# A change to a kernel

A Trainium2 kernel in raw Bass. Each change is traced through the code before it is run; then its result is given, and at the end why.

## The inputs

From the reference program:

~~~python
kernel_name = 'mk_macaron_d1_jaxref_r8_70c780'
~~~

The reference program's inputs, by name, type and shape:

~~~text
L0_attn_x: float32 [4, 1024, 128]
L0_attn_Wq: float32 [128, 128]
L0_attn_bq: float32 [128]
L0_attn_Wk: float32 [128, 128]
L0_attn_bk: float32 [128]
L0_attn_Wv: float32 [128, 128]
L0_attn_bv: float32 [128]
L0_attn_Wp: float32 [128, 128]
L0_attn_bp: float32 [128]
L0_ffn_wqkv: float32 [2, 128, 1536]
L0_ffn_q_scale: float32 [2, 64]
L0_ffn_k_scale: float32 [2, 64]
L0_ffn_wo: float32 [2, 512, 128]
L0_ffn_ln_g: float32 [2, 128]
L0_ffn_ln_b: float32 [2, 128]
L0_ffn_w1: float32 [2, 128, 682]
L0_ffn_b1: float32 [2, 682]
L0_ffn_w2: float32 [2, 341, 128]
L0_ffn_b2: float32 [2, 128]
~~~

## The kernel

This version passes the check below. Parts that the changes do not touch are left out, as marked.

~~~python
from contextlib import ExitStack
import numpy as np
import concourse.bass as bass
from concourse import mybir
FP32 = mybir.dt.float32
BF16 = mybir.dt.bfloat16
ALU = mybir.AluOpType
ACT = mybir.ActivationFunctionType
AX = mybir.AxisListType
P = 128
B, T, C = 4, 1024, 128
NT = T // P
LAYERS = 2
FH, FD, WIN = 8, 64, 64
PAIRS = FH // 2
INNER = FH * FD
HID = int(C * 4 * 2 / 3)
CH = 3
HC = -(-HID // CH)
QK_SCALE = 8.0
H, DH = 16, 8
QUADS = H // 4
PARTS = 3
# ... lines 24 to 32 left out
MROWS = 4 * DH
MASKED = -1e30
def rotary_tables():
    half = np.arange(0, FD, 2, dtype=np.float32)
# ... lines 37 to 42 left out
    scale = (base[None, :].astype(np.float64) ** power[:, None]).astype(np.float32)
    scale = np.concatenate([scale, scale], axis=-1)
    cos, sin = np.cos(freqs), np.sin(freqs)
    sign = np.concatenate([-np.ones(FD // 2), np.ones(FD // 2)]).astype(np.float32)
    out = np.empty((2, T, 2, FD), np.float32)
    out[0, :, 0] = cos * scale * np.float32(QK_SCALE)
    out[1, :, 0] = sin * scale * sign * np.float32(QK_SCALE)
# ... lines 50 to 58 stand in the diff
    c[:, C_CENTRE:C_CENTRE + P] = np.eye(P) - 1.0 / P
    i, j = np.arange(WIN)[:, None], np.arange(WIN)[None]
    causal, back = j <= i, i <= j
    rows = np.empty((2, 2, WIN, P), np.float32)
# ... lines 63 to 72 stand in the diff
        self.used_semaphores = []
def semaphore(nc, m, ctx, name):
    handle = ctx.enter_context(nc.semaphore(name))
# ... lines 76 to 87 left out
class LayerNorm:
    def __init__(self, nc, m, ctx, name, dst):
        self.nc, self.m, self.dst = nc, m, dst
        self.sq, self.log_var, self.rstd = (
            ctx.enter_context(nc.sbuf_tensor(f"{name}_{n}", [P, 2, 512], FP32)) for n in ("sq", "log_var", "rstd"))
# ... lines 93 to 110 left out
    def scalar(self, act):
        nc, m, N = self.nc, self.m, B * T // 512
        nc.scalar.preload_act_table_set("natural_log_exp_and_others")
        for n in range(N + 1):
# ... lines 115 to 119 left out
            if n >= 1:
                k = n - 1
                act.wait_ge(self.varred, k + 1)
                nc.scalar.activation(self.log_var[:, k % 2, :], m.bank[4 + k % 2][:, :], ACT.Ln,
                                     bias=m.eps[:, :]).then_inc(self.logged, 1)
# ... lines 125 to 127 left out
                nc.scalar.activation(self.rstd[:, k % 2, :], self.log_var[:, k % 2, :], ACT.Exp,
                                     scale=-0.5).then_inc(self.rstd_ready, 1)
# ... lines 130 to 148 left out
def setup_phase(nc, m, a, dst, binary, small_in, aw_in):
    ctx = ExitStack()
    with ctx:
        def sb(name, shape, dt=FP32):
            return ctx.enter_context(nc.sbuf_tensor(name, shape, dt))
        def sem(name):
            return semaphore(nc, m, ctx, name)
        x_rows = sb("su_x_rows", [P, B * NT, C])
        consts = sb("su_consts", [P, C_END])
# ... lines 158 to 162 left out
        zeroed = sem("su_zeroed")
# ... lines 164 to 173 left out
        ready = sem("su_ready")
# ... lines 175 to 224 left out
        def _(act):
            for q, name in enumerate(("L0_ffn_q_scale", "L0_ffn_k_scale")):
                rows = a[name].rearrange("(a l) d -> a l d", a=1)
# ... lines 228 to 232 left out
            act.dma_start(base[:, :, :, :, :], a["rot"].rearrange("a p t q d -> p a t q d")).then_inc(t_in, 16)
# ... lines 234 to 236 left out
        @block.vector
        def _(dve):
            dve.wait_ge(c_in, 16)
# ... lines 240 to 248 stand in the diff
            dve.wait_ge(aw_in, 16 * 4)
            nc.vector.tensor_reduce(total[:, :], w[:, :, :], AX.X, ALU.add, apply_absolute_value=True)
            nc.vector.tensor_scalar(positive[:, :, :], w[:, :, :], 0.0, None, ALU.is_gt).then_inc(summed, 1)
# ... lines 252 to 302 left out
def ffn_phase(nc, m, name):
    ctx = ExitStack()
    with ctx:
        def sb(n, shape, dt=FP32):
            return ctx.enter_context(nc.sbuf_tensor(f"{name}_{n}", shape, dt))
        def sem(n):
            return semaphore(nc, m, ctx, f"{name}_{n}")
        hT = sb("hT", [P, B, P])
        rot = [sb(f"rot{b}", [P, 2 * INNER]) for b in range(B)]
        rot2 = [sb(f"rot2{i}", [P, 2 * INNER]) for i in range(2)]
        sq = [sb(f"sq{i}", [P, 2 * INNER]) for i in range(2)]
        ss = sb("ss", [P, B, 2 * FH])
# ... lines 315 to 328 stand in the diff
        x1 = sb("x1", [P, B, P + 1])
        h2 = sb("h2", [P, B, P])
        hn = sb("hn", [P, B * P])
        u = sb("u", [HC, CH, B * P])
        zeroed, ht_staged, x1_zero, x1_before = (
            sem(s) for s in ("zeroed", "ht_staged", "x1_zero", "x1_before"))
# ... lines 335 to 349 stand in the diff
        block = ctx.enter_context(nc.Block())
        qk_pair = m.psum[:, 0:2, :]
        def pair(b):
            return m.psum[:, 2 + 2 * (b % 2):4 + 2 * (b % 2), :]
# ... lines 354 to 357 left out
        class Tile:
# ... lines 359 to 361 left out
            def cur(self, b):
                return self.it * B + (B + b + 1)
            def prev(self, b):
                return self.it * B + (b + 1)
            def now(self):
                return self.it + 2
            def before(self):
                return self.it + 1
            def chunk(self, k):
                return self.it * CH + (k + 1)
            def copied(self, copies=1):
                return self.it * (16 * copies) + 16 * copies
        def tile(it):
            return Tile(it // NT, it % NT, it)
        def turns(engine, turn, before_layer=None):
            turn(None, None, tile(0))
            turn(tile(0), None, tile(1))
            for l in range(LAYERS):
# ... lines 380 to 382 left out
                with engine.Fori(0, NT - 2 if last else NT) as t:
                    def ahead(k):
                        it = t + (l * NT + k)
                        return Tile(l, t + k, it) if last else Tile(it // NT, it % NT, it)
                    turn(ahead(1), Tile(l, t, t + l * NT), ahead(2))
            turn(tile(LAYERS * NT - 1), tile(LAYERS * NT - 2), None)
# ... lines 389 to 399 stand in the diff
                for i in range(2):
                    last = nc.tensor.matmul(qk_pair[:, i, :], hT[:, b, :],
# ... lines 402 to 474 stand in the diff
                                 start=True, stop=True).then_inc(cen_ready, 1)
            def variance(f, n):
                if n:
                    pe.wait_ge(v_evicted, n.cur(B - 1))
                pe.wait_ge(csq_ready, f.now())
# ... lines 480 to 490 left out
            def project_down(f, alone=False):
                for k in range(CH):
                    if alone or k == 0:
                        pe.wait_ge(u_ready, f.chunk(k if alone else CH - 1))
                    last = nc.tensor.matmul(G_BANK[:, :], m.w_all[0:HC, f.l, 512 + 2 * CH * HC + k * P:512 + 2 * CH * HC + (k + 1) * P],
                                            u[:, k, :], start=k == 0, stop=k == CH - 1)
# ... lines 497 to 553 stand in the diff
            for b in range(B):
                act.sem_inc(vmix_done[b], 16)
            def squares(n, b):
                act.wait_ge(qk_ready, n.cur(b))
                act.wait_ge(ss_ready, n.cur(b) - 2)
# ... lines 559 to 565 stand in the diff
                act.wait_ge(vmix_done[b], n.copied())
                nc.scalar.activation(v_cur[b][:, :, 0:FD], V_BANK[:, :].rearrange("p (h d) -> p h d", h=FH),
                                     ACT.Copy).then_inc(v_evicted, 1)
            def norms(n, b):
# ... lines 570 to 587 stand in the diff
            def deviation(f):
                act.wait_ge(var_ready, f.now())
                nc.scalar.activation(hn[:, :], A_BANK[:, :], ACT.Ln, bias=m.eps[:, :]).then_inc(lv_ready, 1)
                act.wait_ge(lv_ready, f.now())
                nc.scalar.activation(hn[:, :], hn[:, :], ACT.Exp, scale=-0.5).then_inc(rstd_ready, 1)
            def gelu(f, k, alone=False):
# ... lines 594 to 659 stand in the diff
            nc.vector.memset(x1[:, :, :], 0.0).then_inc(x1_zero, 1)
            dve.sem_inc(out_done, NT)
            def before_layer(l):
                dve.wait_ge(out_done, l * NT + NT)
                dve.wait_ge(x1_zero, l + 1)
                nc.vector.memset(x1[:, :, P:P + 1], 0.0).then_inc(x1_zero, 1)
# ... lines 666 to 673 stand in the diff
                two = m.tab[:, bass.ds(n.l * (2 * NT) + n.t + NT, 1), :].rearrange("p a (q d) -> p (a q) d", q=2).unsqueeze(2).broadcast_to([P, 2, FH, FD])
                dst = rot2[b % 2][:, :].rearrange("p (q h d) -> p q h d", q=2, h=FH)
                for i in range(2):
                    last = nc.vector.tensor_tensor(dst[:, :, :, 32 * i:32 * i + 32], qk[:, :, :, 32 - 32 * i:64 - 32 * i],
# ... lines 678 to 705 stand in the diff
                out = pair(b)[:, :, 0:4 * (FD + 1)].rearrange("p a (h d) -> p a h d", h=4)
                nc.vector.reciprocal(rden[:, b, :].rearrange("p (a h) -> p a h", a=2), out[:, :, :, FD]).then_inc(rd_ready, 1)
                dve.wait_ge(rd_ready, n.cur(b))
                dve.wait_ge(ot_ready, n.cur(b) - 2)
                nc.vector.tensor_tensor(o[b % 2][:, :].rearrange("p (a h d) -> p a h d", a=2, h=4), out[:, :, :, 0:FD],
                                        rden[:, b, :].rearrange("p (a h) -> p a h", a=2).unsqueeze(3).broadcast_to([P, 2, 4, FD]),
                                        ALU.mult).then_inc(o_ready, 1)
            def add_attention(f):
                x_in = m.xs[:, f.l, :, bass.ds(f.t * P + 1, P)]
                dve.wait_ge(x1_zero, 1)
                dve.wait_ge(out_done, f.it + NT)
                nc.vector.tensor_copy(x1[:, :, 0:1], x1[:, :, P:P + 1]).then_inc(x1_before, 1)
                dve.wait_ge(x1_before, f.it + 1)
                dve.wait_ge(wo_ready, f.now())
                nc.vector.tensor_tensor(x1[:, :, 1:P + 1], G_BANK[:, :].rearrange("p (b t) -> p b t", b=B),
                                        x_in, ALU.add).then_inc(x1_done, 1)
                dve.wait_ge(x1_done, f.now())
                nc.vector.tensor_copy(h2[0:64, :, :], x1[0:64, :, 1:P + 1])
                nc.vector.tensor_copy(h2[64:128, :, :], x1[64:128, :, 0:P]).then_inc(h2_staged, 1)
# ... lines 725 to 732 left out
            def add_gated(f):
# ... lines 734 to 736 left out
                nc.vector.scalar_tensor_tensor(x_out, G_BANK[:, :].rearrange("p (b t) -> p b t", b=B), m.b2_all[:, f.l:f.l + 1],
                                               x1[:, :, 1:P + 1], ALU.add, ALU.add).then_inc(out_done, 1)
                if f.l == LAYERS - 1:
                    x = m.X[:, :].rearrange("p (b t) -> p b t", b=B)[:, :, bass.ds(f.t * P, P)]
                    dve.wait_ge(x1_zero, 1)
                    dve.wait_ge(out_done, f.it + NT + 1)
# ... lines 743 to 865 stand in the diff
        if isinstance(b, int):
            v = scratch[which, b:b + 1, :, :, 4 * j:4 * j + 4, :]
# ... lines 868 to 872 left out
    for i in range(PARTS):
        rows = slice(i * PARTS * DH, (i + 1) * PARTS * DH)
        sp.dma_start(K[rows, :, :].rearrange("p h t -> p (h t)"),
                     quad(1)[i * DH:(i + 1) * DH].unsqueeze(0).broadcast_to([PARTS, DH, 4 * T])).then_inc(done, 16)
def load_max_stacks(sp, scratch, Qm, Km, b, j, done):
    def head(which, h):
# ... lines 879 to 881 left out
    for h in range(4):
        group = slice(32 * h, 32 * h + 32)
        sp.dma_start(Qm[group, :], head(0, h).unsqueeze(0).broadcast_to([2, 2 * DH, T])).then_inc(done, 16)
        for i in range(2):
            half = slice(32 * h + 16 * i, 32 * h + 16 * i + 16)
            sp.dma_start(Km[half, :], head(1, h)[i * DH:(i + 1) * DH].unsqueeze(0).broadcast_to([2, DH, T])).then_inc(done, 16)
def project_phase(nc, m, a, stream, V, Y, Q, K, Qm, Km, scratch, binary):
    N = B * T // 512
    ctx = ExitStack()
    with ctx:
        def sb(n, shape, dt=FP32):
            return ctx.enter_context(nc.sbuf_tensor(f"prj_{n}", shape, dt))
        def sem(n):
            return semaphore(nc, m, ctx, f"prj_{n}")
# ... lines 896 to 899 left out
        def part(u, i):
# ... lines 901 to 906 left out
        qk_ready, part1, rest_ready, part2, part3, v_ready, v_done = (
            sem(s) for s in ("qk_ready", "part1", "rest_ready", "part2", "part3", "v_ready", "v_done"))
        stored = [[sem(f"stored{b}{i}") for i in range(2)] for b in range(B)]
        third_stored = [[sem(f"third_stored{b}{i}") for i in range(2)] for b in range(B)]
        stacks, zeroed = sem("stacks"), sem("zeroed")
# ... lines 912 to 1034 left out
        def sb(n, shape, dt=FP32):
            return ctx.enter_context(nc.sbuf_tensor(f"att_{n}", shape, dt))
        def sem(n):
            return semaphore(nc, m, ctx, f"att_{n}")
        vq = [sb(f"vq{s}", [P, NT, 4, DH + 1]) for s in range(SLOTS)]
        Qm, Km = Qm + [sb("Qm2", [P, T], BF16)], Km + [sb("Km2", [P, T], BF16)]
        probs = [sb(f"probs{r}", [P, 4, 512]) for r in range(2)]
        neg_half = sb("neg_half", [P, SLOTS, 32, 2])
        neg_max = sb("neg_max", [P, 2, 16])
# ... lines 1044 to 1132 left out
            def scores(q, u, e):
                qc, kt = u // NT, u % NT
                pe.wait_ge(e_done, q.pairs(u, e))
                for h in (2 * e, 2 * e + 1):
                    last = nc.tensor.matmul(e_slot(e)[:, h % 2, :], K[q.slot()][:, h, kt * P:(kt + 1) * P],
                                            Q[q.slot()][:, h, qc * 512:(qc + 1) * 512], start=True, stop=True)
                last.then_inc(e_filled, 1)
# ... lines 1140 to 1222 left out
            def stage(q, ahead):
                k = q.n + ahead
                src = V[:, bass.ds(k // QUADS * NT, NT), bass.ds(k % QUADS * 32, 32)].rearrange("p t (h d) -> p t h d", h=4)
                nc.vector.tensor_copy(vq[q.slot(ahead)][:, :, :, 0:DH], src).then_inc(v_staged, 1)
# ... lines 1227 to 1281 left out
        def sem(n):
            return semaphore(nc, m, ctx, f"outp_{n}")
# ... lines 1284 to 1316 left out
def store_phase(nc, m, a):
    ctx = ExitStack()
    with ctx:
        rows = ctx.enter_context(nc.sbuf_tensor("st_rows", [P, B * NT, C], FP32))
# ... lines 1321 to 1344 left out
def build(nc, a):
    ctx = ExitStack()
    with ctx:
        m = Memory()
        def sb(name, shape, dt=FP32):
            return ctx.enter_context(nc.sbuf_tensor(name, shape, dt))
        m.w_cols = 512 + 2 * CH * HC + CH * P
        m.psum = ctx.enter_context(nc.psum_tensor("psum", [P, 8, 512], FP32))
        m.bank = [m.psum[:, i, :] for i in range(8)]
# ... lines 1354 to 1359 left out
        m.tab = sb("tab", [P, LAYERS * 2 * NT, 2 * FD])
        m.ident = sb("ident", [P, P])
        m.centre = sb("centre", [P, P])
# ... lines 1363 to 1371 stand in the diff
            return m.xs[:, 0, n // 2, 1 + (n % 2) * 512:1 + (n % 2 + 1) * 512]
        small_in, aw_in = (ctx.enter_context(nc.semaphore(name)) for name in ("small_in", "aw_in"))
# ... lines 1374 to 1377 left out
        with ExitStack() as branch:
            m.att_w, m.att_bias, m.bv_row, V, Y = (
                branch.enter_context(nc.sbuf_tensor(name, shape, FP32)) for name, shape in (
# ... lines 1381 to 1414 left out
~~~

## The check

Each version is built for the chip and then run in the instruction-level simulator with its race detector on. The run must end, and the outputs must be finite and agree with the reference within bounds. A version can fail by a data race, a semaphore race, a deadlock, NaN or inf, wrong values, a read of memory that it has not written, or a refusal by the build. The simulator fills memory that was never written with NaN and refuses most reads of bytes that still belong to an earlier tile.

## Change 1, to the kernel above

~~~diff
--- before.py
+++ after.py
@@ -50,9 +50,8 @@
     out[0, :, 1] = cos / scale
     out[1, :, 1] = sin / scale * sign
     return np.ascontiguousarray(out.reshape(2, NT, P, 2, FD).transpose(0, 2, 1, 3, 4))
-C_ID, C_CENTRE, C_MASK_Q = 0, P, 2 * P
-C_MASK_K = C_MASK_Q + 4 * P
-C_END = C_MASK_K + 2 * WIN
+C_ID, C_CENTRE, C_MASK = 0, P, 2 * P
+C_END = C_MASK + 2 * P
 def constants():
     c = np.zeros((P, C_END), np.float32)
     c[:, C_ID:C_ID + P] = np.eye(P)
@@ -63,10 +62,7 @@
     for later in range(2):
         rows[later, 0] = np.concatenate([np.where(back & bool(later), 0, MASKED), np.where(causal, 0, MASKED)], axis=1)
         rows[later, 1] = np.concatenate([np.where(back, 0, MASKED), np.where(causal, 0, MASKED)], axis=1)
-    for head in range(2):
-        c[head * WIN:(head + 1) * WIN, C_MASK_Q:C_MASK_K] = rows.transpose(2, 0, 1, 3).reshape(WIN, 4 * P)
-    for k, mask in enumerate((rows[0, 0], rows[1, 0])):
-        c[:, C_MASK_K + k * WIN:C_MASK_K + (k + 1) * WIN] = mask.T
+    c[:, C_MASK:] = rows.reshape(2, P, P).transpose(1, 0, 2).reshape(P, 2 * P)
     return c
 class Memory:
     def __init__(self):
@@ -240,9 +236,7 @@
             nc.vector.tensor_copy(m.ident[:, :], consts[:, C_ID:C_ID + P])
             nc.vector.tensor_copy(m.centre[:, :], consts[:, C_CENTRE:C_CENTRE + P])
             nc.vector.tensor_copy(m.ident_b[:, :], consts[:, C_ID:C_ID + P])
-            nc.vector.memset(m.ones_b[:, :], 1.0)
-            nc.vector.tensor_copy(m.mask_q[:, :, :], consts[:, C_MASK_Q:C_MASK_K].rearrange("p (a n) -> p a n", a=2))
-            nc.vector.tensor_copy(m.mask_k[:, :, :], consts[:, C_MASK_K:C_MASK_K + 2 * WIN].rearrange("p (a n) -> p a n", a=2)).then_inc(ready, 1)
+            nc.vector.tensor_copy(m.mask[:, :, :], consts[:, C_MASK:].rearrange("p (a n) -> p a n", a=2)).then_inc(ready, 1)
             for n in range(B * NT // 4):
                 dve.wait_ge(x_tr, n + 1)
                 nc.vector.tensor_copy(m.X[:, n * 512:(n + 1) * 512], m.bank[n % 4][:, :]).then_inc(x_ev, 1)
@@ -315,14 +309,12 @@
         ssc = sb("ssc", [P, B, 2 * FH])
         log_ss = sb("log_ss", [P, B, 2 * FH])
         rnorm = sb("rnorm", [P, B, 2 * FH])
-        q_pad = [sb(f"q_pad{b}", [P, PAIRS, 2, 2, WIN]) for b in range(B)]
-        k_blk = [sb(f"k_blk{b}", [P, PAIRS, 3, WIN]) for b in range(B)]
-        q_rnd = [sb(f"q_rnd{i}", [P, PAIRS, 2, 2, WIN], BF16) for i in range(2)]
-        k_rnd = [sb(f"k_rnd{i}", [P, PAIRS, 3, WIN], BF16) for i in range(2)]
+        qkT = [sb(f"qkT{b}", [P, 2, PAIRS, 3 * WIN]) for b in range(B)]
+        neg_max = sb("neg_max", [P, B, FH])
+        shift = sb("shift", [P, B, FH])
+        probsT = [sb(f"probsT{i}", [P, FH, P]) for i in range(2)]
         v_cur = [sb(f"v_cur{b}", [P, FH, FD + 1]) for b in range(B)]
         v_mix = [sb(f"v_mix{b}", [P, FH, FD + 1]) for b in range(B)]
-        neg_max = sb("neg_max", [P, B, PAIRS * 2])
-        diag = [sb(f"diag{i}", [P, 2, PAIRS, P], BF16) for i in range(2)]
         rden = sb("rden", [P, B, FH])
         o = [sb(f"o{i}", [P, INNER]) for i in range(2)]
         oT = sb("oT", [P, 4, B, P])
@@ -335,15 +327,15 @@
         kprev_done, vprev_done, vmix_done = ([sem(f"{s}{b}") for b in range(B)]
                                              for s in ("kprev_done", "vprev_done", "vmix_done"))
         per_b = ("qk_ready", "v_ready", "sq_ready", "ss_ready", "ssc_ready", "rn_log", "rn_ready",
-                 "rot_done", "add_done", "qkn_ready", "tr_ready", "qk_evicted", "rounded",
-                 "v_evicted", "s_ready", "max_ready", "d_ready", "st_ready", "p_ready",
-                 "pv_ready", "rd_ready", "o_ready", "ot_ready", "ot_evicted")
+                 "rot_done", "add_done", "k_ready", "tr_ready", "qk_evicted", "v_evicted", "s_ready",
+                 "max_ready", "shift_ready", "p_ready", "pt_ready", "pt_evicted", "pv_ready", "rd_ready",
+                 "o_ready", "ot_ready", "ot_evicted")
+        (qk_ready, v_ready, sq_ready, ss_ready, ssc_ready, rn_log, rn_ready,
+         rot_done, add_done, k_ready, tr_ready, qk_evicted, v_evicted, s_ready,
+         max_ready, shift_ready, p_ready, pt_ready, pt_evicted, pv_ready, rd_ready,
+         o_ready, ot_ready, ot_evicted) = [sem(s) for s in per_b]
         per_it = ("wo_ready", "x1_done", "h2_staged", "cen_ready", "csq_ready", "var_ready",
                   "lv_ready", "rstd_ready", "hn_ready", "w2_ready", "out_done")
-        (qk_ready, v_ready, sq_ready, ss_ready, ssc_ready, rn_log, rn_ready,
-         rot_done, add_done, qkn_ready, tr_ready, qk_evicted, rounded,
-         v_evicted, s_ready, max_ready, d_ready, st_ready, p_ready,
-         pv_ready, rd_ready, o_ready, ot_ready, ot_evicted) = [sem(s) for s in per_b]
         (wo_ready, x1_done, h2_staged, cen_ready, csq_ready, var_ready,
          lv_ready, rstd_ready, hn_ready, w2_ready, out_done) = [sem(s) for s in per_it]
         a_ready, g_ready, gelu_done, u_ready = sem("a_ready"), sem("g_ready"), sem("gelu_done"), sem("u_ready")
@@ -389,11 +381,11 @@
             turn(None, tile(LAYERS * NT - 1), None)
         @block.tensor
         def _(pe):
-            for s in (qk_ready, v_ready, tr_ready, s_ready, st_ready, pv_ready, ot_ready):
+            for s in (qk_ready, v_ready, tr_ready, s_ready, pt_ready, pv_ready, ot_ready):
                 pe.sem_inc(s, B)
             for s in (wo_ready, cen_ready, var_ready, w2_ready):
                 pe.sem_inc(s, 1)
-            def project(n, b, f=None):
+            def project_qk(n, b):
                 pe.wait_ge(ht_staged, n.copied(2))
                 pe.wait_ge(rot_done, n.cur(b) - 1)
                 pe.wait_ge(sq_ready, n.cur(b) - 1)
@@ -402,73 +394,67 @@
                                             m.wqkv[:, bass.ds(n.l, 1), i * INNER:(i + 1) * INNER].rearrange("p a n -> p (a n)"),
                                             start=True, stop=True)
                 last.then_inc(qk_ready, 1)
-                if b:
-                    pe.wait_ge(v_evicted, n.cur(b) - 1)
-                elif f:
-                    pe.wait_ge(u_ready, f.chunk(CH - 1))
+            def project_v(n, b):
+                pe.wait_ge(v_evicted, n.cur(b) - 1)
                 nc.tensor.matmul(V_BANK[:, :], hT[:, b, :],
                                  m.wqkv[:, bass.ds(n.l, 1), 2 * INNER:3 * INNER].rearrange("p a n -> p (a n)"),
                                  start=True, stop=True).then_inc(v_ready, 1)
             def turn_qk(n, b):
-                pe.wait_ge(qkn_ready, n.cur(b))
+                pe.wait_ge(k_ready, n.cur(b))
                 pe.wait_ge(ot_evicted, n.cur(b) - 2)
                 for i in range(8):
                     last = nc.tensor.transpose(pair(b)[:, i // 4, (i % 4) * P:(i % 4 + 1) * P],
                                                rot[b][:, i * P:(i + 1) * P], m.ident[:, :])
                 last.then_inc(tr_ready, 1)
             def scores(n, b):
-                pe.wait_ge(rounded, n.cur(b))
-                for i in range(2):
-                    nc.tensor.matmul(pair(b)[:, i, :].rearrange("p (j n) -> p j n", j=2), m.ident_b[:, :],
-                                     m.mask_q[:, bass.ds(n.later, 1), :].broadcast_to([P, 2, 2 * P]),
+                pe.wait_ge(qk_evicted, n.cur(b))
+                for h2 in range(2):
+                    nc.tensor.matmul(pair(b)[:, h2, :].rearrange("p (j n) -> p j n", j=PAIRS), m.ident_b[:, :],
+                                     m.mask[:, bass.ds(n.later, 1), :].broadcast_to([P, PAIRS, P]),
                                      start=True, stop=False, skip_group_check=True)
                 for j in range(PAIRS):
-                    for w in range(2):
-                        o_ = (j % 2 * 2 + w) * P
-                        last = nc.tensor.matmul(
-                            pair(b)[:, j // 2, o_:o_ + P], q_rnd[b % 2][:, j, w, :, :].rearrange("p h i -> p (h i)"),
-                            k_rnd[b % 2][:, j, w:w + 2, :].rearrange("p a j -> p (a j)"),
-                            start=False, stop=True, skip_group_check=True)
+                    for h2 in range(2):
+                        for w in range(2):
+                            half = slice(FD * h2, FD * h2 + FD)
+                            last = nc.tensor.matmul(
+                                pair(b)[WIN * w:WIN * (w + 1), h2, j * P:(j + 1) * P],
+                                qkT[b][half, 0, j, WIN * (w + 1):WIN * (w + 2)],
+                                qkT[b][half, 1, j, WIN * w:WIN * (w + 2)],
+                                start=False, stop=True, skip_group_check=True)
                 last.then_inc(s_ready, 1)
-            def scores_turned(n, b):
-                pe.wait_ge(d_ready, n.cur(b))
-                for w in range(2):
-                    mask = m.mask_k[:, bass.ds(n.later, 1), :] if w == 0 else m.mask_k[:, 1:2, :]
-                    nc.tensor.matmul(pair(b)[:, w, :].rearrange("p (h i) -> p h i", h=FH), m.ident_b[:, :],
-                                     mask.broadcast_to([P, FH, WIN]),
-                                     start=True, stop=False, skip_group_check=True)
-                    nc.tensor.matmul(pair(b)[:, w, :], m.ones_b[:, :], diag[b % 2][:, w, :, :].rearrange("p j i -> p (j i)"),
-                                     start=False, stop=False, skip_group_check=True)
-                    for j in range(PAIRS):
-                        last = nc.tensor.matmul(
-                            pair(b)[:, w, j * P:(j + 1) * P], k_blk[b][:, j, w:w + 2, :].rearrange("p a j -> p (a j)"),
-                            q_pad[b][:, j, w, :, :].rearrange("p h i -> p (h i)"),
-                            start=False, stop=True, skip_group_check=True)
-                last.then_inc(st_ready, 1)
+            def turn_probs(n, b):
+                pe.wait_ge(p_ready, n.cur(b))
+                for h in range(FH):
+                    last = nc.tensor.transpose(pair(b)[:, h // 4, (h % 4) * P:(h % 4 + 1) * P],
+                                               rot[b][:, h * P:(h + 1) * P], m.ident[:, :])
+                last.then_inc(pt_ready, 1)
             def outputs(n, b):
-                pe.wait_ge(p_ready, n.cur(b))
+                pe.wait_ge(pt_evicted, n.cur(b))
                 pe.wait_ge(v_evicted, n.cur(b))
                 pe.wait_ge(vmix_done[b], n.copied() + 16)
                 pe.wait_ge(vprev_done[b], n.copied())
-                probs = rot[b][:, :].rearrange("p (w h i) -> p w h i", w=2, h=FH)
                 for h in range(FH):
                     for w in range(2):
                         last = nc.tensor.matmul(
                             pair(b)[WIN * w:WIN * (w + 1), h // 4, (h % 4) * (FD + 1):(h % 4 + 1) * (FD + 1)],
-                            probs[:, w, h, :], (v_cur if w else v_mix)[b][:, h, :], start=True, stop=True)
+                            probsT[b % 2][:, h, WIN * w:WIN * (w + 1)], (v_cur if w else v_mix)[b][:, h, :],
+                            start=True, stop=True)
                 last.then_inc(pv_ready, 1)
             def turn_outputs(n, b):
                 pe.wait_ge(o_ready, n.cur(b))
                 for i in range(4):
                     last = nc.tensor.transpose(pair(b)[:, 0, i * P:(i + 1) * P], o[b % 2][:, i * P:(i + 1) * P], m.ident[:, :])
                 last.then_inc(ot_ready, 1)
-            def project_out(f):
-                pe.wait_ge(ot_evicted, f.cur(B - 1))
-                pe.wait_ge(out_done, f.it + NT)
-                for k in range(4):
+            def project_out(f, part):
+                if part == 0:
+                    pe.wait_ge(ot_evicted, f.cur(B - 1))
+                    pe.wait_ge(out_done, f.it + NT)
+                for k in (2 * part, 2 * part + 1):
                     last = nc.tensor.matmul(G_BANK[:, :], m.w_all[:, f.l, k * P:(k + 1) * P],
-                                            oT[:, k, :, :].rearrange("p b t -> p (b t)"), start=k == 0, stop=k == 3)
-                last.then_inc(wo_ready, 1)
+                                            oT[:, k, :, :].rearrange("p b t -> p (b t)"), start=k == 0, stop=k == 3,
+                                            skip_group_check=True)
+                if part == 1:
+                    last.then_inc(wo_ready, 1)
             def centre(f):
                 pe.wait_ge(h2_staged, f.now())
                 nc.tensor.matmul(G_BANK[:, :], m.centre[:, :], h2[:, :, :].rearrange("p b t -> p (b t)"),
@@ -497,57 +483,78 @@
                 last.then_inc(w2_ready, 1)
             def turn(n, f, x):
                 if n:
-                    turn_qk(n, 0)
+                    project_qk(n, 3)
                     turn_qk(n, 1)
-                    project(n, 2)
-                if f:
-                    project_out(f)
-                if n:
-                    scores(n, 0)
+                    turn_probs(n, 0)
+                if f:
+                    project_out(f, 0)
+                if n:
                     scores(n, 1)
+                    outputs(n, 0)
+                    project_v(n, 3)
+                if f:
+                    project_out(f, 1)
+                if n:
+                    turn_outputs(n, 0)
+                if x:
+                    project_qk(x, 0)
+                if n:
+                    turn_qk(n, 2)
                 if f:
                     centre(f)
                 if n:
-                    project(n, 3)
-                    scores_turned(n, 0)
+                    turn_probs(n, 1)
+                    scores(n, 2)
                 if f:
                     variance(f, n)
                 if n:
-                    scores_turned(n, 1)
-                    outputs(n, 0)
-                if f:
+                    outputs(n, 1)
+                if x:
+                    if f:
+                        pe.wait_ge(lv_ready, f.now())
+                    project_v(x, 0)
+                if n:
+                    turn_outputs(n, 1)
+                if f:
+                    if x:
+                        pe.wait_ge(v_evicted, x.cur(0))
                     gated(f, 0, n is None)
-                if n:
-                    outputs(n, 1)
-                    turn_outputs(n, 0)
+                if x:
+                    project_qk(x, 1)
+                if n:
+                    turn_qk(n, 3)
+                    turn_probs(n, 2)
+                    scores(n, 3)
                 if f:
                     gated(f, 1, n is None)
                 if n:
-                    turn_outputs(n, 1)
-                    turn_qk(n, 2)
-                    turn_qk(n, 3)
+                    outputs(n, 2)
                 if f:
                     gated(f, 2, n is None)
-                if x:
-                    project(x, 0, f)
-                if n:
-                    scores(n, 2)
-                    scores(n, 3)
+                if n:
+                    turn_outputs(n, 2)
+                if x:
+                    project_qk(x, 2)
+                    if f:
+                        pe.wait_ge(u_ready, f.chunk(CH - 1))
+                    project_v(x, 1)
+                    turn_qk(x, 0)
                 if f:
                     project_down(f, n is None)
-                if x:
-                    project(x, 1)
-                if n:
-                    scores_turned(n, 2)
-                    scores_turned(n, 3)
-                    outputs(n, 2)
+                if n:
+                    turn_probs(n, 3)
+                if x:
+                    scores(x, 0)
+                if n:
                     outputs(n, 3)
-                    turn_outputs(n, 2)
+                if x:
+                    project_v(x, 2)
+                if n:
                     turn_outputs(n, 3)
             turns(pe, turn)
         @block.scalar
         def _(act):
-            for s in (sq_ready, v_evicted, rn_log, rn_ready, qk_evicted, p_ready, ot_evicted):
+            for s in (sq_ready, v_evicted, rn_log, rn_ready, qk_evicted, p_ready, pt_evicted, ot_evicted):
                 act.sem_inc(s, B)
             for s in (csq_ready, lv_ready, rstd_ready):
                 act.sem_inc(s, 1)
@@ -559,7 +566,7 @@
                 nc.scalar.activation(sq[b % 2][:, :], qk_pair, ACT.Square).then_inc(sq_ready, 1)
             def values(n, b):
                 if isinstance(n.it, int):
-                    act.wait_ge(zeroed, 1)
+                    act.wait_ge(zeroed, 2)
                 act.wait_ge(v_ready, n.cur(b))
                 act.wait_ge(pv_ready, n.prev(b))
                 act.wait_ge(vprev_done[b], n.copied())
@@ -570,18 +577,33 @@
                 act.wait_ge(ssc_ready, n.cur(b))
                 nc.scalar.activation(log_ss[:, b, :], ssc[:, b, :], ACT.Ln).then_inc(rn_log, 1)
                 act.wait_ge(rn_log, n.cur(b))
-                act.wait_ge(qkn_ready, n.prev(b))
+                act.wait_ge(k_ready, n.prev(b))
+                act.wait_ge(p_ready, n.prev(b))
                 nc.scalar.activation(rnorm[:, b, :], log_ss[:, b, :], ACT.Exp, scale=-0.5).then_inc(rn_ready, 1)
             def evict_qk(n, b):
                 if isinstance(n.it, int):
-                    act.wait_ge(zeroed, 2)
+                    act.wait_ge(zeroed, 1)
                 act.wait_ge(tr_ready, n.cur(b))
-                act.wait_ge(st_ready, n.prev(b))
+                act.wait_ge(s_ready, n.prev(b))
                 act.wait_ge(kprev_done[b], n.copied())
-                nc.scalar.activation(k_blk[b][:, :, 1:3, :], pair(b)[:, 1, :].rearrange("p (j w i) -> p j w i", j=PAIRS, w=2), ACT.Copy)
-                qt = pair(b)[:, 0, :].rearrange("p (j w i) -> p j w i", j=PAIRS, w=2)
-                nc.scalar.activation(q_pad[b][0:64, :, :, 0, :], qt[0:64], ACT.Copy)
-                nc.scalar.activation(q_pad[b][64:128, :, :, 1, :], qt[64:128], ACT.Copy).then_inc(qk_evicted, 1)
+                nc.scalar.activation(qkT[b][:, :, :, WIN:3 * WIN], pair(b).rearrange("p q (j i) -> p q j i", j=PAIRS),
+                                     ACT.Copy).then_inc(qk_evicted, 1)
+            def exponentials(n, b):
+                act.wait_ge(shift_ready, n.cur(b))
+                for h in range(FH):
+                    last = nc.scalar.activation(rot[b][:, h * P:(h + 1) * P], pair(b)[:, h % 2, (h // 2) * P:(h // 2 + 1) * P],
+                                                ACT.Exp, bias=shift[:, b, h:h + 1], scale=rnorm[:, b, h:h + 1])
+                last.then_inc(p_ready, 1)
+            def evict_probs(n, b):
+                act.wait_ge(pt_ready, n.cur(b))
+                act.wait_ge(pv_ready, n.cur(b) - 2)
+                nc.scalar.activation(probsT[b % 2][:, :, :].rearrange("p h t -> p (h t)"),
+                                     pair(b).rearrange("p a n -> p (a n)"), ACT.Copy).then_inc(pt_evicted, 1)
+            def evict_outputs(n, b):
+                act.wait_ge(ot_ready, n.cur(b))
+                act.wait_ge(wo_ready, n.before())
+                nc.scalar.activation(oT[:, :, b, :], pair(b)[:, 0, :].rearrange("p (k t) -> p k t", k=4),
+                                     ACT.Copy).then_inc(ot_evicted, 1)
             def square_centred(f):
                 act.wait_ge(cen_ready, f.now())
                 nc.scalar.activation(hn[:, :], G_BANK[:, :], ACT.Square).then_inc(csq_ready, 1)
@@ -594,66 +616,69 @@
                 act.wait_ge(g_ready, f.chunk(k))
                 nc.scalar.activation(u[:, k, :], ag_banks(k, alone)[1][0:HC, :], ACT.Gelu,
                                      bias=m.b1_all[:, f.l, CH + k:CH + k + 1]).then_inc(gelu_done, 1)
-            def exponentials(n, b):
-                act.wait_ge(st_ready, n.cur(b))
-                nc.scalar.activation(rot[b][:, :].rearrange("p (w n) -> p w n", w=2), pair(b), ACT.Exp).then_inc(p_ready, 1)
-            def evict_outputs(n, b):
-                act.wait_ge(ot_ready, n.cur(b))
-                act.wait_ge(wo_ready, n.before())
-                nc.scalar.activation(oT[:, :, b, :], pair(b)[:, 0, :].rearrange("p (k t) -> p k t", k=4),
-                                     ACT.Copy).then_inc(ot_evicted, 1)
             def turn(n, f, x):
                 if not n:
                     nc.scalar.preload_act_table_set("natural_log_exp_and_others")
                 if n:
-                    evict_qk(n, 0)
+                    squares(n, 3)
                     evict_qk(n, 1)
-                    squares(n, 2)
-                    values(n, 2)
-                    norms(n, 2)
+                    evict_probs(n, 0)
+                    exponentials(n, 1)
+                    values(n, 3)
+                    norms(n, 3)
+                    evict_outputs(n, 0)
+                if x:
+                    squares(x, 0)
+                if n:
+                    evict_qk(n, 2)
                 if f:
                     square_centred(f)
                 if n:
-                    squares(n, 3)
-                    values(n, 3)
-                    exponentials(n, 0)
+                    evict_probs(n, 1)
                 if f:
                     deviation(f)
                 if n:
-                    norms(n, 3)
-                    exponentials(n, 1)
-                if f:
-                    gelu(f, 0, n is None)
-                if n:
-                    evict_outputs(n, 0)
-                if f:
-                    gelu(f, 1, n is None)
-                if n:
-                    evict_outputs(n, 1)
-                    evict_qk(n, 2)
-                    evict_qk(n, 3)
-                if f:
-                    gelu(f, 2, n is None)
-                    if n:
-                        nc.scalar.preload_act_table_set("natural_log_exp_and_others")
-                if x:
-                    squares(x, 0)
+                    exponentials(n, 2)
+                if x:
                     values(x, 0)
                     norms(x, 0)
+                if n:
+                    evict_outputs(n, 1)
+                if f:
+                    gelu(f, 0, n is None)
+                if x:
                     squares(x, 1)
+                if n:
+                    evict_qk(n, 3)
+                    evict_probs(n, 2)
+                if f:
+                    gelu(f, 1, n is None)
+                    gelu(f, 2, n is None)
+                if n:
+                    evict_outputs(n, 2)
+                if f and n:
+                    nc.scalar.preload_act_table_set("natural_log_exp_and_others")
+                if x:
+                    norms(x, 1)
+                if n:
+                    exponentials(n, 3)
+                if x:
                     values(x, 1)
-                if n:
-                    exponentials(n, 2)
-                if x:
-                    norms(x, 1)
-                if n:
-                    exponentials(n, 3)
-                    evict_outputs(n, 2)
+                    evict_qk(x, 0)
+                    squares(x, 2)
+                if n:
+                    evict_probs(n, 3)
+                if x:
+                    exponentials(x, 0)
+                    values(x, 2)
+                if n:
                     evict_outputs(n, 3)
+                if x:
+                    norms(x, 2)
             turns(act, turn)
         @block.vector
         def _(dve):
-            for s in (ss_ready, ssc_ready, rot_done, qkn_ready, rounded, max_ready, rd_ready, o_ready):
+            for s in (ss_ready, rot_done, max_ready, rd_ready, o_ready):
                 dve.sem_inc(s, B)
             for s in (x1_done, h2_staged, hn_ready):
                 dve.sem_inc(s, 1)
@@ -666,8 +691,8 @@
                 dve.wait_ge(x1_zero, l + 2)
             def rotate(n, b):
                 qk = qk_pair.rearrange("p q (h d) -> p q h d", h=FH)
-                dve.wait_ge(sq_ready, n.cur(b))
-                dve.wait_ge(pv_ready, n.prev(b))
+                dve.wait_ge(qk_ready, n.cur(b))
+                dve.wait_ge(pt_ready, n.prev(b))
                 one = m.tab[:, bass.ds(n.l * (2 * NT) + n.t, 1), :].rearrange("p a (q d) -> p (a q) d", q=2).unsqueeze(2).broadcast_to([P, 2, FH, FD])
                 nc.vector.tensor_tensor(rot[b][:, :].rearrange("p (q h d) -> p q h d", q=2, h=FH), qk, one, ALU.mult)
                 dve.wait_ge(add_done, n.cur(b) - 2)
@@ -678,28 +703,15 @@
                                                    two[:, :, :, 32 * i:32 * i + 32], ALU.mult)
                 last.then_inc(rot_done, 1)
             def sums(n, b):
+                dve.wait_ge(sq_ready, n.cur(b))
+                dve.wait_ge(ssc_ready, n.prev(b))
                 nc.vector.tensor_reduce(ss[:, b, :], sq[b % 2][:, :].rearrange("p (h d) -> p h d", d=FD),
                                         AX.X, ALU.add).then_inc(ss_ready, 1)
-                dve.wait_ge(ss_ready, n.cur(b))
-                dve.wait_ge(rn_log, n.prev(b))
-                nc.vector.tensor_scalar(ssc[:, b, :], ss[:, b, :], 1e-24, None, ALU.max).then_inc(ssc_ready, 1)
-            def normalise(n, b):
-                dve.wait_ge(add_done, n.cur(b))
-                dve.wait_ge(rn_ready, n.cur(b))
-                r = rot[b][:, :].rearrange("p (h d) -> p h d", d=FD)
-                nc.vector.tensor_tensor(r, r, rnorm[:, b, :].unsqueeze(2).broadcast_to([P, 2 * FH, FD]),
-                                        ALU.mult).then_inc(qkn_ready, 1)
-            def round_qk(n, b):
-                dve.wait_ge(qk_evicted, n.cur(b))
-                dve.wait_ge(s_ready, n.cur(b) - 2)
-                nc.vector.tensor_copy(q_rnd[b % 2][:, :, :, :, :].rearrange("p j w h i -> p (j w h i)"),
-                                      q_pad[b][:, :, :, :, :].rearrange("p j w h i -> p (j w h i)"))
-                dve.wait_ge(kprev_done[b], n.copied())
-                nc.vector.tensor_copy(k_rnd[b % 2][:, :, :, :].rearrange("p j a i -> p (j a i)"),
-                                      k_blk[b][:, :, :, :].rearrange("p j a i -> p (j a i)")).then_inc(rounded, 1)
             def maximum(n, b):
                 dve.wait_ge(s_ready, n.cur(b))
-                nc.vector.tensor_reduce(neg_max[:, b, :], pair(b).rearrange("p a (h j) -> p (a h) j", h=4),
+                dve.wait_ge(shift_ready, n.prev(b))
+                nc.vector.tensor_reduce(neg_max[:, b, :].rearrange("p (j a) -> p a j", a=2),
+                                        pair(b).rearrange("p a (j n) -> p a j n", j=PAIRS),
                                         AX.X, ALU.max, negate=True).then_inc(max_ready, 1)
             def divide(n, b):
                 dve.wait_ge(pv_ready, n.cur(b))
@@ -743,123 +755,139 @@
                     nc.vector.scalar_tensor_tensor(x, x_out, 0.5, x, ALU.mult, ALU.add)
             def turn(n, f, x):
                 if n:
-                    round_qk(n, 0)
-                    round_qk(n, 1)
-                    rotate(n, 2)
-                if f:
-                    add_attention(f)
-                if n:
-                    maximum(n, 0)
-                    sums(n, 2)
-                    maximum(n, 1)
-                    normalise(n, 2)
                     rotate(n, 3)
                     sums(n, 3)
+                    maximum(n, 1)
+                    divide(n, 0)
+                if f:
+                    add_attention(f)
+                if x:
+                    rotate(x, 0)
+                    sums(x, 0)
+                if n:
+                    maximum(n, 2)
+                    divide(n, 1)
                 if f:
                     scale_centred(f)
-                if n:
-                    normalise(n, 3)
-                    divide(n, 0)
+                if x:
+                    rotate(x, 1)
                 if f:
                     gate(f, 0, n is None)
-                if n:
-                    divide(n, 1)
+                if x:
+                    sums(x, 1)
+                if n:
+                    maximum(n, 3)
                 if f:
                     gate(f, 1, n is None)
                 if n:
-                    round_qk(n, 2)
+                    divide(n, 2)
                 if f:
                     gate(f, 2, n is None)
-                if n:
-                    round_qk(n, 3)
-                if x:
-                    rotate(x, 0)
-                if n:
-                    maximum(n, 2)
-                if x:
-                    sums(x, 0)
-                if n:
-                    maximum(n, 3)
-                if x:
-                    normalise(x, 0)
+                if x:
+                    rotate(x, 2)
+                    sums(x, 2)
                 if f:
                     add_gated(f)
                 if x:
-                    rotate(x, 1)
-                    sums(x, 1)
-                    normalise(x, 1)
-                if n:
-                    divide(n, 2)
+                    maximum(x, 0)
+                if n:
                     divide(n, 3)
             turns(dve, turn, before_layer)
         @block.gpsimd
         def _(pool):
-            for s in (add_done, d_ready):
+            for s in (add_done, ssc_ready, k_ready, shift_ready):
                 pool.sem_inc(s, B)
             for b in range(B):
-                nc.gpsimd.memset(k_blk[b][:, :, 2, :], 0.0)
+                last = nc.gpsimd.memset(qkT[b][:, 1, :, 2 * WIN:3 * WIN], 0.0)
+            last.then_inc(zeroed, 1)
+            for b in range(B):
                 last = nc.gpsimd.memset(v_cur[b][:, :, :], 1.0)
             last.then_inc(zeroed, 1)
-            for b in range(B):
-                last = nc.gpsimd.memset(q_pad[b][:, :, :, :, :], 0.0)
-            last.then_inc(zeroed, 1)
+            pool.wait_ge(zeroed, 2)
             def add(n, b):
                 pool.wait_ge(rot_done, n.cur(b))
                 nc.gpsimd.tensor_tensor(rot[b][:, :], rot[b][:, :], rot2[b % 2][:, :], ALU.add).then_inc(add_done, 1)
-            def spread(n, b):
+            def clip(n, b):
+                pool.wait_ge(ss_ready, n.cur(b))
+                pool.wait_ge(rn_log, n.prev(b))
+                nc.gpsimd.tensor_scalar(ssc[:, b, :], ss[:, b, :], 1e-24, None, ALU.max).then_inc(ssc_ready, 1)
+            def normalise_keys(n, b):
+                pool.wait_ge(rn_ready, n.cur(b))
+                pool.wait_ge(add_done, n.cur(b))
+                k = rot[b][:, INNER:].rearrange("p (h d) -> p h d", d=FD)
+                nc.gpsimd.tensor_tensor(k, k, rnorm[:, b, FH:].unsqueeze(2).broadcast_to([P, FH, FD]),
+                                        ALU.mult).then_inc(k_ready, 1)
+            def scale_maximum(n, b):
                 pool.wait_ge(max_ready, n.cur(b))
-                nc.gpsimd.tensor_tensor(diag[b % 2][:, :, :, :],
-                                        neg_max[:, b, :].rearrange("p (j w) -> p w j", w=2).unsqueeze(3).broadcast_to([P, 2, PAIRS, P]),
-                                        m.ident[:, :].unsqueeze(1).unsqueeze(1).broadcast_to([P, 2, PAIRS, P]),
-                                        ALU.mult).then_inc(d_ready, 1)
+                pool.wait_ge(p_ready, n.prev(b))
+                nc.gpsimd.tensor_tensor(shift[:, b, :], neg_max[:, b, :], rnorm[:, b, 0:FH], ALU.mult).then_inc(shift_ready, 1)
             def turn(n, f, x):
                 if n:
-                    add(n, 2)
-                    spread(n, 0)
-                    spread(n, 1)
+                    normalise_keys(n, 2)
                     add(n, 3)
+                    clip(n, 3)
+                    scale_maximum(n, 1)
+                if n:
+                    normalise_keys(n, 3)
                 if x:
                     add(x, 0)
-                if n:
-                    spread(n, 2)
-                    spread(n, 3)
-                if x:
+                    clip(x, 0)
+                if n:
+                    scale_maximum(n, 2)
+                if x:
+                    normalise_keys(x, 0)
                     add(x, 1)
+                    clip(x, 1)
+                if n:
+                    scale_maximum(n, 3)
+                if x:
+                    normalise_keys(x, 1)
+                    add(x, 2)
+                    clip(x, 2)
+                    scale_maximum(x, 0)
             turns(pool, turn)
         @block.sync
         def _(sp):
             def stage(n):
                 if not isinstance(n.it, int):
                     sp.lower_val(n.it + 1)
-                    sp.wait_ge(zeroed, 1)
+                    sp.wait_ge(zeroed, 2)
                 sp.wait_ge(v_ready, n.prev(B - 1))
                 sp.wait_ge(out_done, n.it + 1)
                 for half in range(2):
                     rows = slice(64 * half, 64 * half + 64)
                     sp.dma_start(hT[rows, :, :], m.xs[rows, bass.ds(n.l, 1), :, bass.ds(n.t * P + (1 - half), P)]
                                  .rearrange("p a b t -> p (a b) t")).then_inc(ht_staged, 16)
-            def keep(n, b):
+            def keep_keys(n, b):
                 if isinstance(n.it, int):
-                    sp.wait_ge(zeroed, 1)
-                sp.wait_ge(st_ready, n.prev(b))
-                sp.dma_start(k_blk[b][:, :, 0, :], k_blk[b][:, :, 2, :]).then_inc(kprev_done[b], 16)
+                    sp.wait_ge(zeroed, 2)
+                sp.wait_ge(s_ready, n.prev(b))
+                sp.dma_start(qkT[b][:, 1, :, 0:WIN], qkT[b][:, 1, :, 2 * WIN:3 * WIN]).then_inc(kprev_done[b], 16)
+            def keep_values(n, b):
                 sp.wait_ge(pv_ready, n.prev(b))
                 sp.dma_start(v_mix[b][0:64, :, :], v_cur[b][64:128, :, :]).then_inc(vprev_done[b], 16)
             def mix(n, b):
                 sp.wait_ge(v_evicted, n.cur(b))
                 sp.dma_start(v_mix[b][64:128, :, :], v_cur[b][0:64, :, :]).then_inc(vmix_done[b], 16)
             def turn(n, f, x):
-                if n:
-                    mix(n, 2)
+                if x:
+                    stage(x)
+                if n:
                     mix(n, 3)
                 if x:
-                    stage(x)
-                    keep(x, 0)
-                    keep(x, 1)
+                    keep_keys(x, 0)
+                    keep_values(x, 0)
                     mix(x, 0)
+                if x:
+                    keep_keys(x, 1)
+                    keep_values(x, 1)
+                if x:
+                    keep_keys(x, 2)
+                    keep_values(x, 2)
                     mix(x, 1)
-                    keep(x, 2)
-                    keep(x, 3)
+                    mix(x, 2)
+                    keep_keys(x, 3)
+                    keep_values(x, 3)
             turns(sp, turn)
 def load_stacks(sp, scratch, Q, K, b, j, done):
     def quad(which):
@@ -1363,9 +1391,7 @@
         m.mean_ones = sb("mean_ones", [P, P])
         m.eps = sb("eps", [P, 1])
         m.ident_b = sb("ident_b", [P, P], BF16)
-        m.ones_b = sb("ones_b", [P, P], BF16)
-        m.mask_q = sb("mask_q", [P, 2, 2 * P], BF16)
-        m.mask_k = sb("mask_k", [P, 2, WIN], BF16)
+        m.mask = sb("mask", [P, 2, P], BF16)
         binary = nc.dram_tensor("binary_weights", (P, 4, C), FP32, kind="Internal").ap()
         scratch = nc.dram_tensor("qk_parts", (2, B, PARTS, DH, H, T), BF16, kind="Internal").ap()
         def stream(n):
~~~

### Trace

1. Hunks in order.
- Constants: `C_MASK_Q`/`C_MASK_K` become one `C_MASK` of 2*P columns.
- Setup DVE: the `ones_b` memset and the `mask_q`/`mask_k` copies become one `m.mask` copy carrying `ready`.
- Phase buffers: `q_pad`, `k_blk`, `q_rnd`, `k_rnd`, `diag` go; `qkT`, `shift`, `probsT` arrive; `neg_max` becomes [P,B,FH]. The semaphore list changes.
- PE: `project` is split; `scores` uses fp32 K=64 tiles; `turn_probs` replaces `scores_turned`; `project_out` has two parts; new order.
- ACT: new `evict_qk`, `exponentials`, `evict_probs`; new order.
- DVE: `rotate` waits `qk_ready` and `pt_ready`; `sums` waits `sq_ready`; `normalise` and `round_qk` go.
- Pool: `clip`, `normalise_keys`, `scale_maximum`.
- SP: `keep` is split and reordered.
- build: `m.mask` [P,2,P] BF16.

2. Mask layout. `rows` is (2,2,64,128); `reshape(2, P, P)` gives [later, w*64+i, key], and the transpose gives [128, later, key], 256 columns, which is `C_END - C_MASK`. In `scores`, `m.mask[:, ds(later,1), :]` broadcasts [P,1,P] to [P,4,P], 512 columns, one bank. Closed.

3. Head indexing. The transposes put heads 2j and 2j+1 on partitions 0-63 and 64-127. `evict_qk` writes [P,2,4,128] at columns 64:192. The scores for w=0 take queries 64:128 and keys 0:128 (previous window, then first); w=1 takes queries 128:192 and keys 64:192. Output goes to bank h2, columns j*128. `exponentials` reads bank h%2, column (h//2)*P, and `neg_max` is viewed as `(j a) -> a j`, so index h=2j+a. They agree. `turn_probs` transposes [query,key] to [key,query], and `outputs` multiplies query half w with `v_mix` or `v_cur`. Right.

4. Arithmetic. Keys are normalised on Pool and queries stay raw. exp(r*s - r*max) with r = `rnorm[:, b, h]` > 0 equals the normalised softmax. Every row has an unmasked diagonal, and a masked score gives exp of a hugely negative number, 0. `rnorm` 0:8 is q and 8:16 is k. No NaN is seen.

5. PSUM bits and row tiles. The mask matmul has `start=True` over all 128 partitions of each bank, which sets every bit; the `start=False` products then add. The Trainium skill's PSUM page warns of two row tiles writing one bank and quadrant: head half h2 writes only bank h2, so the two half tiles use different banks.

6. Even pair (banks 2,3) through one period: turn_qk(0), scores(0), turn_probs(0), outputs(0), turn_outputs(0), turn_qk(2). The waits are `ot_evicted cur-2`, `qk_evicted`, `p_ready`, `pt_evicted`, `o_ready`. The DVE `maximum` precedes the ACT `exponentials` through `max_ready`, Pool, `shift_ready`. Ordered.

7. Semaphore values. `cur(b)` needs b to advance in order. PE: qk n3,x0,x1,x2; turn_qk and scores n1,n2,n3,x0; turn_probs 0..3. ACT, DVE and Pool keep the same sequences. `ssc_ready`, `k_ready` and `shift_ready` get B from Pool, `pt_ready` from PE, `pt_evicted` from ACT. For tile 0, `prev(0)` = 1 against 4. Fine.

8. Is SBUF reuse covered?
- `rot[b]`: probabilities are written after `shift_ready`, which follows scores and turn_qk. The next `rotate` waits `pt_ready prev`.
- `rnorm`: `norms` waits `k_ready prev` and `p_ready prev`; the latter also follows the Pool read.
- `neg_max` waits `shift_ready prev`; `shift` waits `p_ready prev`; `ss` waits `ssc_ready prev`; `ssc` waits `rn_log prev`.
- `scale_maximum` has no `rn_ready` wait, but Pool's `normalise_keys` of the same tile and b comes first and holds `rn_ready, n.cur(b)`.
- `probsT` waits `pv_ready cur-2`.

9. Key carry. `keep_keys` waits `s_ready prev`; `evict_qk` waits `kprev_done`, then `scores` waits `qk_evicted`. Columns 128:192 are zeroed first, and `zeroed` 1 or 2 is waited before the first eviction or copy. `v_cur` and `v_mix` follow `vprev_done` and `vmix_done` as before.

10. The bank shared by V and A looks like one bank, though its definition is left out. project_v(x,0) waits `lv_ready f` and `v_evicted` of n3; gated(f,0) waits `v_evicted x.cur(0)`; project_v(x,1) waits `u_ready` chunk 2. G_BANK between the two parts of `project_out`: scores, outputs and V intervene, none on G_BANK.

11. Deadlock, steady turn. ACT evict_outputs(n,0) needs `wo_ready` from part 1, issued on PE before turn_outputs(n,0). ACT values(n,3) needs project_v(n,3), behind outputs(n,0), whose evict_probs stands earlier on ACT. PE gated(f,0) needs values(x,0), behind exponentials(n,2), which needs scores(n,2), earlier on PE. DVE rotate(x,1) needs project_qk(x,1), behind gated(f,0), which needs scale_centred, earlier on DVE. Pool normalise_keys(x,0) needs norms(x,0), behind exponentials(n,2), whose scale_maximum is earlier on Pool. PE turn_probs(n,3) needs exponentials(n,3), before values(x,1) on ACT. SP mix(x,1) precedes keep(x,3), needed only next turn. stage(x) needs project_v(n,3), which waits on nothing later on SP. No cycle; the None turns drop terms.

12. `qk_pair`, banks 0 and 1. `rotate` formerly waited `sq_ready`; now it waits `qk_ready, n.cur(b)`, as `squares` on ACT does. Can ACT and DVE read the same bank together? Yes, nothing orders them. The PSUM page says two engines reading one bank and quadrant raise a collision on the chip. For data, both are reads, and the PE overwrite waits `rot_done` and `sq_ready`. Whether the simulator's detector reports a pair of reads is not settled by the printed code, so this stays a real risk.

13. Legality and space. Pool touches only SBUF (`ss`, `rot`, `neg_max`, `rnorm`). The ACT scale and bias are [P,1] SBUF columns. The removed buffers hold about 39 KiB per partition and the new ones about 32 KiB. The local `h2` in `scores` does not hide the buffer used in `centre`.

14. Weighing. Layout, counts, reuse and progress all close. The riskiest new access is DVE's read of `qk_pair` beside ACT's `Square`. The overwrite is closed by `pe.wait_ge(rot_done, n.cur(b) - 1)` and its `sq_ready` neighbour, leaving only the read-read pair, which has no data hazard. The forecast is a pass, with a bank conflict as the main alternative.

Verdict before the run: it passes the check (chance of passing: 62 in 100).

### Result

The version failed with a data race.

~~~text
PsumBankConflict: PSUM bank conflict (core 0): DVE READ(psum) and the earlier Activation READ(psum) both use PSUM bank 0, partitions 0-31, and nothing orders them: the earlier instruction is Activation instruction #32 and engine DVE is only synchronized with Activation instructions through #31.
Prior Instruction I-1790 : ACT Activation wait:S[f0_ss_ready]>=3 out=[dt.float32@f0_sq0_set:[[1024, 128], [1, 1024]]] in=[dt.float32@psum_set:[[4096, 128], [1, 1024]], 0, 1, 0] func=ActivationFunctionType.Square  update:S[f0_sq_ready]++1
Current Instruction I-2518 : DVE TensorTensor wait:S[f0_pt_ready]>=1 out=[dt.float32@f0_rot0_set:[[1024, 128], [1, 1024]]] in=[dt.float32@psum_set:[[4096, 128], [1, 1024]], dt.float32@tab_set:[[4096, 128], [64, 2], [0, 8], [1, 64]]] op=AluOpType.mult 
~~~

## Trying a fix

Step 12 found it: the Activation `Square` reading `qk_pair` (I-1790, `ss_ready` >= 3) and the DVE multiply (I-2518, `pt_ready` >= 1) share bank 0 unordered. The changed `qk_ready` wait in `rotate` set it off; `rotate` has to wait for `squares` through `sq_ready`.

~~~diff
--- before.py
+++ after.py
@@ -692,5 +692,5 @@
             def rotate(n, b):
                 qk = qk_pair.rearrange("p q (h d) -> p q h d", h=FH)
-                dve.wait_ge(qk_ready, n.cur(b))
+                dve.wait_ge(sq_ready, n.cur(b))
                 dve.wait_ge(pt_ready, n.prev(b))
                 one = m.tab[:, bass.ds(n.l * (2 * NT) + n.t, 1), :].rearrange("p a (q d) -> p (a q) d", q=2).unsqueeze(2).broadcast_to([P, 2, FH, FD])
~~~

`sq_ready` at `n.cur(b)` follows both the projection and the read by `squares`, so both reads of `qk_pair` are ordered. No count changes. The new risk is a cycle at `rotate(x, 1)`, but `gelu(f, 0)` before `squares(x, 1)` needs `scale_centred`, earlier on DVE, and not `gate(f, 0)`. A second bank conflict that this one hid, likely around the left-out A_BANK and G_BANK lines, is the main remaining doubt. Chance of passing: 82 in 100.

The patched version passed the check.

The run confirms that the `sq_ready` wait in `rotate` removes the conflict and that none was hidden behind it; the patched version was not run on a chip. The patch cures the fault. It gives up the overlap of the `Square` with the DVE multiplies, and leaves the wait in `sums` redundant. Ordering `squares` behind `rot_done` would be another place; that was not run. That `gelu(f, 0)` needs `scale_centred` rests on left-out lines of `gated`.

## Why change 1 failed

The rule that decides the case is in the message and in the Trainium skill's PSUM page: two engines in one bank and quadrant collide even when both read. By that page a chip is harmed if the reads overlap, with an error status and mostly wrong read data. Before the change, `dve.wait_ge(sq_ready, n.cur(b))` stood at the head of `rotate` and held all its DVE reads behind the `Square`.

The trace in hindsight. Step 12 reached the right pair and saw that nothing orders it. It then said "For data, both are reads" and left the detector's behaviour open. Step 14 turned that into "no data hazard" and forecast a pass.

That inference fails on what was available. The PSUM page, cited in step 12, says colliding readers mostly get wrong data, so a read pair is a data hazard. The printed check does not name a PSUM bank conflict, so that the simulator reports a pair of reads, and that this counts as a data race, is known only from the result. The wait that the change moved to `sums` comes there after the reads, as `rotate(x, 0)` then `sums(x, 0)` in the DVE turn shows. The closing lines that step 14 quoted guard only the PE overwrite.

To carry over. When a change replaces a wait on another engine's PSUM read with a wait on the producer alone, list every engine that uses that bank and quadrant and find what orders each pair of them, counting an unordered pair of reads by two engines as a conflict.
